# A change to a kernel

A Trainium2 kernel in raw Bass. Each change is traced through the code before it is run; then its result is given, and at the end why.

## The inputs

The reference program's inputs, by name, type and shape:

~~~text
x: float32 [2, 256, 512]
ctx_4096: float32 [2, 512, 512]
L0_attn_Wq: float32 [512, 4096]
L0_attn_bq: float32 [4096]
L0_attn_Wk: float32 [512, 4096]
L0_attn_bk: float32 [4096]
L0_attn_Wv: float32 [512, 4096]
L0_attn_bv: float32 [4096]
L0_attn_Wo: float32 [4096, 512]
L0_attn_bo: float32 [512]
L0_attn_gq: float32 [4096]
L0_attn_gk: float32 [4096]
L0_xattn_x1_scale: float32 [1]
L0_xattn_x1_zp: float32 [1]
L0_xattn_x2_scale: float32 [1]
L0_xattn_x2_zp: float32 [1]
L0_ffn_base_W: float32 [512, 512]
L0_ffn_base_b: float32 [512]
L0_ffn_router_W: float32 [15, 512]
L0_ffn_router_b: float32 [15]
L0_ffn_A: float32 [8, 16, 512]
L0_ffn_B: float32 [8, 512, 16]
L0_ffn_expert_map: int32 [15]
~~~

## The kernel

This version passes the check below. Parts that the changes do not touch are left out, as marked.

~~~python
from contextlib import ExitStack
import concourse.bass as bass
from concourse import mybir
F32 = mybir.dt.float32
F32R = mybir.dt.float32r
BF16 = mybir.dt.bfloat16
I32 = mybir.dt.int32
ALU = mybir.AluOpType
ACT = mybir.ActivationFunctionType
AX = mybir.AxisListType
P = 128
B, S, D = 2, 256, 512
T = B * S
NT = T // P
NC = D // P
SKV = 512
NH, DH = 32, 128
NP = NH // 2
NS = 2 * NH
PW = 2 * DH
INNER = NH * DH
NE, RK, NR = 8, 16, 15
RA = P + NR + 1
EPS_LN, EPS_RMS = 1e-5, 1e-6
ROUND = 12582912.0
MID = 128.0
QMIN, QMAX = 0.0, 255.0
U1 = 2 * NH
def decoder_layer(nc, x, ctx_t, wk, wq, wv, wo, bk, bq, bv, bo, gk, gq, qscal, ra_w, base_b, router_b, bm_w,
                  expert_map, out):
    st = ExitStack()
    with st:
        def sem(name):
            return st.enter_context(nc.semaphore(name))
        def bank(name, shape, dt=F32):
            return st.enter_context(nc.psum_tensor(name, shape, dt))
        base = (nc.sbuf_base + 63) // 64 * 64
        top = [base]
        def place(name, shape, dt, at=None):
            size = {F32: 4, F32R: 4, BF16: 2, I32: 4}[dt]
            for n in shape[1:]:
                size *= n
            if at is None:
                at = top[0]
                top[0] += (size + 31) // 32 * 32
            return nc.alloc_sbuf_tensor_at(name, shape, dt, offset=at), at
        def here(name, shape, dt, at=None):
            return place(name, shape, dt, at)[0]
        xnt_hi = here("xnt_hi", [P, NC, T], F32R)
        xnt_lo = here("xnt_lo", [P, NC, T], F32R)
        k_all, k_at = place("k_all", [P, NH, T], F32)
        q_all, q_at = place("q_all", [P, NH, T], F32)
        v_hi, vh_at = place("v_hi", [P, 2, NT, PW], F32R)
        v_lo, vl_at = place("v_lo", [P, 2, NT, PW], F32R)
        k_hi, kh_at = place("k_hi", [P, T], F32R)
        k_lo, kl_at = place("k_lo", [P, T], F32R)
        q_hi, qh_at = place("q_hi", [P, T], F32R)
        q_lo, ql_at = place("q_lo", [P, T], F32R)
        pt_hi = here("pt_hi", [P, 2, S], F32R)
        pt_lo = here("pt_lo", [P, 2, S], F32R)
        o_hi = here("o_hi", [P, T], F32R)
        o_lo = here("o_lo", [P, T], F32R)
        wo_hi = here("wo_hi", [P, D], F32R)
        wo_lo = here("wo_lo", [P, D], F32R)
        raw, raw_at = place("raw", [P, 4, 512], F32)
        probs = here("probs", [P, 2, 2, S], F32, raw_at + 2 * 2048)
        w_hi = here("w_hi", [P, 2, NC * PW], F32R)
        w_lo = here("w_lo", [P, 2, NC * PW], F32R)
        ident = here("ident", [P, P], F32)
        ident_b = here("ident_b", [P, P], BF16)
        bk_c = here("bk_c", [P, NH], F32)
        bq_c = here("bq_c", [P, NH], F32)
        bv_c = here("bv_c", [P, NH], F32)
        g_c = here("g_c", [P, NH], F32)
        gq_c = here("gq_c", [P, NH], F32)
        mhalf = here("mhalf", [P, NT], F32)
        ssq = here("ssq", [P, NT], F32)
        rk_t = here("rk_t", [P, NT], F32)
        rq_t = here("rq_t", [P, NT], F32)
        nmax = here("nmax", [P, 2, 2], F32)
        nbias = here("nbias", [P, 2, 2], F32)
        rsum = here("rsum", [P, 2, 2], F32)
        rinv = here("rinv", [P, 2, 2], F32)
        stats = here("stats", [P, NT, 6], F32)
        mv = here("mv", [P, NT, 2], F32)
        vare = here("vare", [P, NT], F32)
        rstd = here("rstd", [P, NT], F32)
        sc = here("sc", [P, 8], F32)
        assert top[0] <= nc.sbuf_usable_end, (top[0], nc.sbuf_usable_end)
        half = NT * PW * 4
        acc_k = here("acc_k", [P, T], F32, vh_at + half)
        acc_q = here("acc_q", [P, T], F32, vh_at + half + 2048)
        rkb = here("rkb", [P, T], F32, vl_at + half)
        diag = here("diag", [P, NT, P], F32, vl_at + half + 2048)
        square = here("square", [P, 2, T], F32, vl_at)
        ones = here("ones", [P, P], F32, ql_at)
        xin = here("xin", [P, NT, D], F32, q_at + (NH - NT) * T * 4)
        KS = T * 4
        x_res = here("x_res", [P, NT, D], F32, k_at)
        ctx_f = here("ctx_f", [P, B * NC, SKV], F32, k_at + 4 * KS)
        ctx_q = here("ctx_q", [P, B * NC, SKV], BF16, k_at + 12 * KS)
        ra_f = here("ra_f", [P, NC * RA], F32, k_at + 16 * KS)
        bm_f = here("bm_f", [P, D], F32, k_at + 18 * KS)
        bo_b = here("bo_b", [P, D], F32, k_at + 19 * KS)
        bb_b = here("bb_b", [P, D], F32, k_at + 20 * KS)
        rb_b = here("rb_b", [P, NR], F32, k_at + 21 * KS)
        em_i = here("em_i", [P, NR], I32, k_at + 21 * KS + 64)
        qs_b = here("qs_b", [P, 4], F32, k_at + 21 * KS + 128)
# ... lines 109 to 127 left out
        ra_hi = here("ra_hi", [P, NC * RA], F32R, vh_at)
        ra_lo = here("ra_lo", [P, NC * RA], F32R, vl_at)
        bm_hi = here("bm_hi", [P, D], F32R, kh_at)
        bm_lo = here("bm_lo", [P, D], F32R, kl_at)
        hwt_hi = here("hwt_hi", [P, NT, P], F32R, qh_at)
        hwt_lo = here("hwt_lo", [P, NT, P], F32R, ql_at)
        acc = [bank(f"acc{t}", [P, D]) for t in range(NT)]
        p_v = bank("p_v", [P, 2, PW])
# ... lines 136 to 150 left out
        xt_lo = sem("xt_lo")
        w_hi_done = sem("w_hi_done")
        w_lo_dve = sem("w_lo_dve")
        w_lo_pool = sem("w_lo_pool")
        proj_ready = sem("proj_ready")
        squared = sem("squared")
        summed = sem("summed")
        ssq_ready = sem("ssq_ready")
        ssq_out = sem("ssq_out")
        rms_pow = sem("rms_pow")
        diag_made = sem("diag_made")
        rkb_ready = sem("rkb_ready")
        rkb_out = sem("rkb_out")
        k_normed = sem("k_normed")
        kq_hi = sem("kq_hi")
        kq_lo = sem("kq_lo")
        scores_ready = sem("scores_ready")
# ... lines 168 to 179 left out
        v_hi_done = sem("v_hi_done")
        v_lo_done = sem("v_lo_done")
# ... lines 182 to 214 left out
        def head(a, h):
            return a[:, bass.ds(h, 1), :].rearrange("p a t -> p (a t)")
        def column(a, h):
            return a[:, bass.ds(h, 1)]
        def parts(n):
            return [w[:, n, 0:NC * DH].rearrange("p (c n) -> p c n", c=NC) for w in (w_hi, w_lo)]
        def pair_parts(n):
            return [w[:, n, :].rearrange("p (c n) -> p c n", c=NC) for w in (w_hi, w_lo)]
        block = st.enter_context(nc.Block())
        @block.sync
        def _(sp):
            for t in range(NT):
                sp.dma_start(xin[:, t, :], x[t]).then_inc(x_landed[t], 16)
            for r in range(4):
                sp.dma_start(raw[:, r, :], wk[r]).then_inc(w_landed[r], 16)
            for dst, src in ((bk_c, bk), (bq_c, bq), (bv_c, bv), (g_c, gk), (gq_c, gq)):
                sp.dma_start(dst[:], src).then_inc(const_landed, 16)
            def load_heads(w, i, before):
                for r in range(4):
                    sp.wait_ge(w_lo_dve, before + 4 * i + r - 3)
                    sp.dma_start(raw[:, r, :], w[bass.ds(4 * i + r, 1)].rearrange("a p n -> (a p) n")
                                 ).then_inc(w_landed[r], 16)
            with sp.Fori(1, NH // 4) as i:
                load_heads(wk, i, 0)
            with sp.Fori(0, NH // 4) as i:
                load_heads(wq, i, NH)
            def load_wv(pair, c, n):
                sp.dma_start(raw[:, n, :], wv[bass.ds(2 * pair + c, 1)].rearrange("a p n -> (a p) n")
                             ).then_inc(w_landed[n], 16)
            def load_wo(h):
                sp.dma_start(raw[:, 1, :], wo[bass.ds(h, 1)].rearrange("a p n -> (a p) n")
                             ).then_inc(w_landed[1], 16)
            for n in range(4):
                if n < 2:
                    sp.wait_ge(w_lo_dve, U1 - 3 + n)
                else:
                    sp.wait_ge(w_lo_pool, n - 1)
                load_wv(n // 2, n % 2, n % 2)
            def pair_loads(p):
                for j in range(4):
                    sp.wait_ge(w_lo_pool, 4 * p + j + 3)
                    if j % 2:
                        load_wo(2 * p + j // 2)
                    else:
                        load_wv(p + 2, j // 2, 0)
            with sp.Fori(0, 12) as p:
                pair_loads(p)
            sp.wait_ge(scores_ready, 2 * 22)
            sp.dma_start(qs_b[:], qscal.partition_broadcast(P)).then_inc(tail_landed[0], 16)
            sp.dma_start(ctx_f[:], ctx_t).then_inc(tail_landed[1], 16)
            sp.dma_start(ra_f[:], ra_w).then_inc(tail_landed[2], 16)
            sp.dma_start(bo_b[:], bo.partition_broadcast(P)).then_inc(tail_landed[3], 16)
            for t in range(NT):
                sp.dma_start(x_res[:, t, :], x[t]).then_inc(tail_landed[3], 16)
            sp.dma_start(bm_f[:], bm_w).then_inc(tail_landed[4], 16)
            sp.dma_start(bb_b[:], base_b.partition_broadcast(P)).then_inc(tail_landed[5], 16)
            sp.dma_start(rb_b[:], router_b.partition_broadcast(P)).then_inc(tail_landed[6], 16)
            sp.dma_start(em_i[:], expert_map.partition_broadcast(P)).then_inc(tail_landed[7], 16)
            with sp.Fori(12, NP) as p:
                pair_loads(p)
            for t in range(NT):
                sp.wait_ge(t_out, t + 1)
                sp.dma_start(out[t], xn[:, t, :]).then_inc(stored, 16)
            sp.wait_ge(stored, 16 * NT)
        def quant_product(pe, t):
            b = t // 2
# ... lines 281 to 292 left out
        def low_rank(pe, t):
# ... lines 294 to 296 left out
            hi = ra_hi[:].rearrange("p (c n) -> p c n", c=NC)
            lo = ra_lo[:].rearrange("p (c n) -> p c n", c=NC)
            tt = slice(t * P, (t + 1) * P)
            dst = acc[t][:, 0:RA]
            for c in range(NC):
                pe.matmul(dst, xnt_hi[:, c, tt], hi[:, c, :], start=(c == 0), stop=False)
                pe.matmul(dst, xnt_hi[:, c, tt], lo[:, c, :], start=False, stop=False)
                mm = pe.matmul(dst, xnt_lo[:, c, tt], hi[:, c, :], start=False, stop=(c == NC - 1))
            mm.then_inc(t_ra, 1)
        def base_out(pe, t):
            tt = slice(t * P, (t + 1) * P)
            if t == 0:
                pe.wait_ge(w_lo_pool, NS + 4)
                pe.wait_ge(t_x2, NT)
            for g in range(2):
                hi, lo = pair_parts(g)
                dst = p_flat[t][:, g * PW:(g + 1) * PW]
                for c in range(NC):
                    pe.matmul(dst, xnt_hi[:, c, tt], hi[:, c, :], start=(g == 0 and c == 0), stop=False,
                              skip_group_check=True)
                    pe.matmul(dst, xnt_hi[:, c, tt], lo[:, c, :], start=False, stop=False, skip_group_check=True)
                    pe.matmul(dst, xnt_lo[:, c, tt], hi[:, c, :], start=False, stop=False, skip_group_check=True)
        @block.tensor
        def _(pe):
            pe.wait_ge(consts_made, 1)
# ... lines 322 to 326 left out
            def project(i, r, before):
                u = before + 4 * i + r
                n = r % 2
                pe.wait_ge(w_lo_dve, u + 1)
                if not (isinstance(u, int) and u < 2):
                    pe.wait_ge(squared, u - 1)
                hi, lo = parts(n)
                for c in range(NC):
                    pe.matmul(acc[n][:], hi[:, c, :], xnt_hi[:, c, :], start=(c == 0), stop=False)
                    pe.matmul(acc[n][:], lo[:, c, :], xnt_hi[:, c, :], start=False, stop=False)
                    mm = pe.matmul(acc[n][:], hi[:, c, :], xnt_lo[:, c, :], start=False, stop=(c == NC - 1))
                mm.then_inc(proj_ready, 1)
            def sum_squares(sums, dst, n):
                pe.wait_ge(summed, n)
                for t in range(NT):
                    mm = pe.matmul(dst[:, t:t + 1], sums[:, t * P:(t + 1) * P], ones[:, 0:1],
                                   start=True, stop=True)
                mm.then_inc(ssq_ready, 1)
            pe.wait_ge(xt_lo, NT)
            for r in range(4):
                project(0, r, 0)
            with pe.Fori(1, NH // 4) as i:
                for r in range(4):
                    project(i, r, 0)
# ... lines 351 to 353 left out
            pe.wait_ge(diag_made, NT)
            pe.matmul(p_flat[1], ones[:], diag[:].rearrange("p t n -> p (t n)"), start=True, stop=True
                      ).then_inc(rkb_ready, 1)
            project(0, 2, NH)
            project(0, 3, NH)
            with pe.Fori(1, NH // 4) as i:
                for r in range(4):
                    project(i, r, NH)
            def scores(h, b):
                s = 2 * h + b
                if b == 0:
                    pe.wait_ge(kq_lo, 2 * h + 2)
                if not (isinstance(s, int) and s == 0):
                    pe.wait_ge(exp_done, 2 * s)
                kb = slice(b * S, (b + 1) * S)
                for a in range(2):
                    qa = slice(b * S + a * P, b * S + (a + 1) * P)
                    pe.matmul(p_s[:, a, :], q_hi[:, qa], k_hi[:, kb], start=True, stop=False)
                    pe.matmul(p_s[:, a, :], q_lo[:, qa], k_hi[:, kb], start=False, stop=False)
                    mm = pe.matmul(p_s[:, a, :], q_hi[:, qa], k_lo[:, kb], start=False, stop=True)
                mm.then_inc(scores_ready, 1)
            def transpose_probs(s, b):
                pe.wait_ge(p_normed, s + 1)
                for m in range(2):
                    for a in range(2):
                        mm = pe.transpose(p_t[:, m, a * P:(a + 1) * P],
                                          probs[:, b, a, m * P:(m + 1) * P], ident[:])
                mm.then_inc(pt_ready, 1)
            def v_tile(pair, t, par, split):
                if t == 0:
                    pe.wait_ge(w_lo_pool, split)
                e = 2 * pair + t // 2
                if t % 2 == 0 and not (isinstance(e, int) and e == 0):
                    pe.wait_ge(v_lo_done, e)
                hi, lo = pair_parts(par)
                tt = slice(t * P, (t + 1) * P)
                for c in range(NC):
                    pe.matmul(p_v[:, t % 2, :], xnt_hi[:, c, tt], hi[:, c, :], start=(c == 0), stop=False)
                    pe.matmul(p_v[:, t % 2, :], xnt_hi[:, c, tt], lo[:, c, :], start=False, stop=False)
                    mm = pe.matmul(p_v[:, t % 2, :], xnt_lo[:, c, tt], hi[:, c, :], start=False,
                                   stop=(c == NC - 1))
                if t % 2:
                    mm.then_inc(v_ready, 1)
            def project_out(h, b, first, last):
                if b == 0:
                    pe.wait_ge(o_lo_done, h + 1)
                    pe.wait_ge(w_lo_pool, 2 * h + 6)
                for t in (2 * b, 2 * b + 1):
                    tt = slice(t * P, (t + 1) * P)
                    pe.matmul(acc[t][:], o_hi[:, tt], wo_hi[:], start=first, stop=False, skip_group_check=True)
                    pe.matmul(acc[t][:], o_lo[:, tt], wo_hi[:], start=False, stop=False, skip_group_check=True)
                    mm = pe.matmul(acc[t][:], o_hi[:, tt], wo_lo[:], start=False, stop=last,
                                   skip_group_check=True)
                if b == 1:
                    mm.then_inc(wo_used, 1)
            def probs_v(h, hin, b, par):
                s = 2 * h + b
                pe.wait_ge(pt_lo_done, s + 1)
                for m in range(2):
                    cols = slice(hin * DH, (hin + 1) * DH)
                    vh, vl = v_hi[:, par, 2 * b + m, cols], v_lo[:, par, 2 * b + m, cols]
                    dst = p_o[:, b * S:(b + 1) * S]
                    pe.matmul(dst, vh, pt_hi[:, m, :], start=(m == 0), stop=False)
                    pe.matmul(dst, vl, pt_hi[:, m, :], start=False, stop=False)
                    mm = pe.matmul(dst, vh, pt_lo[:, m, :], start=False, stop=(m == 1))
                mm.then_inc(pv_done, 1)
            def pair(p, par, first=False, last=False):
                for j in range(4):
                    b = j % 2
                    h = 2 * p + j // 2
                    s = 2 * h + b
                    if not (last and j == 3):
                        scores(h + b, 1 - b)
                    transpose_probs(s, b)
                    if not last:
                        v_tile(p + 1, j, 1 - par, 4 if first else 4 * p + 3)
                    if not (first and j < 2):
                        project_out(h - 1, b, first=(first and j >= 2), last=False)
                    if j == 0:
                        pe.wait_ge(v_lo_done, 2 * p + 2)
                    probs_v(h, j // 2, b, par)
            pe.wait_ge(squared, U1)
            v_tile(0, 0, 0, 2)
            v_tile(0, 1, 0, 2)
            sum_squares(acc_q, p_flat[2], U1)
            scores(0, 0)
            v_tile(0, 2, 0, 2)
            v_tile(0, 3, 0, 2)
            pe.wait_ge(ssq_out, 2)
            pair(0, 0, first=True)
            with pe.Fori(0, (NP - 2) // 2) as i:
                pair(2 * i + 1, 1)
                pair(2 * i + 2, 0)
            pair(NP - 1, 1, last=True)
            project_out(NH - 1, 0, False, True)
            project_out(NH - 1, 1, False, True)
            pe.wait_ge(t_ones, 1)
            for b in range(B):
                pe.wait_ge(t_ctxq, 2 * (b + 1))
                for c in range(NC):
# ... lines 454 to 488 left out
        def _(act):
            for t in range(NT):
                act.wait_ge(xt_ready, t + 1)
                act.copy(xnt_hi[:, :, t * P:(t + 1) * P], acc[t][:].rearrange("p (c n) -> p c n", c=NC)
                         ).then_inc(xt_hi, 1)
            def weights_hi(i, r, before, landed):
                u = before + 4 * i + r
                act.wait_ge(w_landed[r], 16 * (landed + i + 1))
                if not (isinstance(u, int) and u < 2):
                    act.wait_ge(proj_ready, u - 1)
                act.copy(w_hi[:, r % 2, 0:NC * DH], raw[:, r, :]).then_inc(w_hi_done, 1)
            def take(i, r, before, dst, bias):
                u = before + 4 * i + r
                act.wait_ge(proj_ready, u + 1)
                if not (isinstance(u, int) and u < 2):
                    act.wait_ge(summed, u - 1)
                h = 4 * i + r
                act.activation(head(dst, h), acc[r % 2][:], ACT.Identity, bias=column(bias, h))
                act.activation(square[:, r % 2, :], acc[r % 2][:], ACT.Square, bias=column(bias, h)
                               ).then_inc(squared, 1)
            act.wait_ge(const_landed, 16 * 5)
            weights_hi(0, 0, 0, 0)
            for r in range(3):
                weights_hi(0, r + 1, 0, 0)
                take(0, r, 0, k_all, bk_c)
            with act.Fori(1, NH // 4) as i:
                weights_hi(i, 0, 0, 0)
                take(i - 1, 3, 0, k_all, bk_c)
                for r in range(3):
                    weights_hi(i, r + 1, 0, 0)
                    take(i, r, 0, k_all, bk_c)
            weights_hi(0, 0, NH, NH // 4)
            take(NH // 4 - 1, 3, 0, k_all, bk_c)
            for r in range(3):
                weights_hi(0, r + 1, NH, NH // 4)
                take(0, r, NH, q_all, bq_c)
            with act.Fori(1, NH // 4) as i:
                weights_hi(i, 0, NH, NH // 4)
                take(i - 1, 3, NH, q_all, bq_c)
                for r in range(3):
                    weights_hi(i, r + 1, NH, NH // 4)
                    take(i, r, NH, q_all, bq_c)
            def pair_weights_hi(n, buf, half_, landed):
                act.wait_ge(w_landed[n], 16 * (NH // 2 + landed))
                act.copy(w_hi[:, buf, half_ * 512:(half_ + 1) * 512], raw[:, n, :]).then_inc(w_hi_done, 1)
            def split_k_hi(h):
                act.copy(k_hi[:], head(k_all, h)).then_inc(kq_hi, 1)
            def split_q_hi(h):
                act.copy(q_hi[:], head(q_all, h)).then_inc(kq_hi, 1)
            def v_half_hi(pair, e, par):
                act.wait_ge(v_ready, 2 * pair + e + 1)
                act.copy(v_hi[:, par, 2 * e:2 * e + 2, :], p_v[:]).then_inc(v_hi_done, 1)
            def exps(h, b):
                s = 2 * h + b
                act.wait_ge(nb_done, s + 1)
                for a in range(2):
                    act.activation(probs[:, b, a, :], p_s[:, a, :], ACT.Exp, bias=nbias[:, b, a:a + 1],
                                   scale=rq_t[:, 2 * b + a:2 * b + a + 1], accum_out=rsum[:, b, a:a + 1]
                                   ).then_inc(exp_done, 1)
            act.wait_ge(proj_ready, U1 - 1)
            pair_weights_hi(0, 0, 0, 1)
            pair_weights_hi(1, 0, 1, 1)
            take(NH // 4 - 1, 3, NH, q_all, bq_c)
            act.wait_ge(k_normed, NH)
            split_k_hi(0)
            act.wait_ge(squared, U1)
            split_q_hi(0)
            pair_weights_hi(0, 1, 0, 2)
            v_half_hi(0, 0, 0)
            pair_weights_hi(1, 1, 1, 2)
            v_half_hi(0, 1, 0)
            exps(0, 0)
            def pair(p, par, last=False):
                for j in range(4):
                    b = j % 2
                    h = 2 * p + j // 2
                    s = 2 * h + b
                    if b == 0 and not (isinstance(h, int) and h == 0):
                        act.wait_ge(pv_done, 2 * h)
                        act.activation(o_hi[:], p_o[:], ACT.Identity, bias=column(bv_c, h - 1)
                                       ).then_inc(o_hi_done, 1)
                    if b == 0 and not (last and j == 2):
                        act.wait_ge(scores_ready, 2 * h + 2)
                        split_k_hi(h + 1)
                        split_q_hi(h + 1)
                    act.wait_ge(pt_ready, s + 1)
                    act.copy(pt_hi[:], p_t[:]).then_inc(pt_hi_done, 1)
                    if not (last and j == 3):
                        exps(h + b, 1 - b)
                    if b == 1 and not last:
                        v_half_hi(p + 1, j // 2, 1 - par)
                    if b == 1:
                        act.wait_ge(w_landed[1], 16 * (NH // 2 + 3 + 2 * p + j // 2))
                        if not (isinstance(h, int) and h == 0):
                            act.wait_ge(wo_used, h)
                        act.copy(wo_hi[:], raw[:, 1, :]).then_inc(w_hi_done, 1)
                    else:
                        pair_weights_hi(0, par, j // 2, 3 + 2 * p + j // 2)
            pair(0, 0)
            with act.Fori(0, (NP - 2) // 2) as i:
                pair(2 * i + 1, 1)
                pair(2 * i + 2, 0)
            pair(NP - 1, 1, last=True)
            act.wait_ge(pv_done, NS)
            act.activation(o_hi[:], p_o[:], ACT.Identity, bias=bv_c[:, NH - 1:NH]).then_inc(o_hi_done, 1)
            act.wait_ge(tail_landed[2], 16)
# ... lines 595 to 617 left out
        def _(pool):
            made = sem("made")
            pool.memset(ident[:], 0.0).then_inc(made, 1)
            pool.memset(mhalf[:], -0.5).then_inc(made, 1)
            pool.memset(ones[:], 1.0).then_inc(made, 1)
            pool.memset(acc_k[:], 0.0).then_inc(made, 1)
            pool.memset(acc_q[:], 0.0).then_inc(made, 1)
# ... lines 625 to 633 left out
            def add_square(i, r, before, sums):
                u = before + 4 * i + r
                pool.wait_ge(squared, u + 1)
                if not (isinstance(u, int) and u == 0):
                    pool.wait_ge(summed, u)
                pool.tensor_tensor(sums[:], sums[:], square[:, r % 2, :], ALU.add).then_inc(summed, 1)
            for r in range(4):
                add_square(0, r, 0, acc_k)
            with pool.Fori(1, NH // 4) as i:
                for r in range(4):
                    add_square(i, r, 0, acc_k)
            pool.wait_ge(ssq_out, 1)
            pool.tensor_tensor(rk_t[:], ssq[:], mhalf[:], ALU.pow).then_inc(rms_pow, 1)
            for r in range(4):
                add_square(0, r, NH, acc_q)
            with pool.Fori(1, NH // 4) as i:
                for r in range(4):
                    add_square(i, r, NH, acc_q)
            def chunk_lo(dst, hi, slot, n):
                pool.wait_ge(w_hi_done, U1 + n + 1)
                pool.tensor_tensor(dst, raw[:, slot, :], hi, ALU.subtract).then_inc(w_lo_pool, 1)
            def pair_chunk_lo(buf, half_, slot, n):
                cols = slice(half_ * 512, (half_ + 1) * 512)
                chunk_lo(w_lo[:, buf, cols], w_hi[:, buf, cols], slot, n)
            def split_kq_lo(h):
                pool.wait_ge(kq_hi, 2 * h + 1)
                pool.tensor_tensor(k_lo[:], head(k_all, h), k_hi[:], ALU.subtract).then_inc(kq_lo, 1)
                pool.wait_ge(kq_hi, 2 * h + 2)
                pool.tensor_tensor(q_lo[:], head(q_all, h), q_hi[:], ALU.subtract).then_inc(kq_lo, 1)
            pair_chunk_lo(0, 0, 0, 0)
            pair_chunk_lo(0, 1, 1, 1)
            pool.wait_ge(ssq_ready, 2)
            split_kq_lo(0)
            pool.wait_ge(ssq_out, 2)
            pool.tensor_tensor(rq_t[:], ssq[:], mhalf[:], ALU.pow).then_inc(rms_pow, 1)
            pair_chunk_lo(1, 0, 0, 2)
            pair_chunk_lo(1, 1, 1, 3)
            def pair(p, par, last=False):
                for j in range(4):
                    h = 2 * p + j // 2
                    if j % 2 == 0 and not (last and j == 2):
                        split_kq_lo(h + 1)
                    if j % 2:
                        chunk_lo(wo_lo[:], wo_hi[:], 1, 4 + 4 * p + j)
                    else:
                        pair_chunk_lo(par, j // 2, 0, 4 + 4 * p + j)
            pair(0, 0)
            with pool.Fori(0, (NP - 2) // 2) as i:
                pair(2 * i + 1, 1)
                pair(2 * i + 2, 0)
            pair(NP - 1, 1, last=True)
            pool.memset(ones_b[:], 1.0).then_inc(t_ones, 1)
            pool.wait_ge(t_hi, 1)
            pool.tensor_tensor(ra_lo[:], ra_f[:], ra_hi[:], ALU.subtract).then_inc(t_lo, 1)
            pool.wait_ge(t_hi, 2)
            pool.tensor_tensor(bm_lo[:], bm_f[:], bm_hi[:], ALU.subtract).then_inc(t_lo, 1)
            for t in range(2 * NT):
                pool.wait_ge(t_var, t + 1)
# ... lines 692 to 694 left out
        def _(dve):
            links = 0
            def link(ins):
                nonlocal links
                links += 1
                ins.then_inc(chain, 1)
                dve.wait_ge(chain, links)
            def variance(src, t, ready):
                link(dve.bn_stats(stats[:, t, :], src))
                link(dve.bn_aggr(mv[:, t, :], stats[:, t, :]))
                dve.tensor_scalar(vare[:, t:t + 1], mv[:, t, 1:2], EPS_LN, None, ALU.add).then_inc(ready, 1)
            for t in range(NT):
                dve.wait_ge(x_landed[t], 16)
                variance(xin[:, t, :], t, ln_var)
                if t >= 1:
                    dve.wait_ge(gpow, t)
                    dve.tensor_scalar(xin[:, t - 1, :], xin[:, t - 1, :], mv[:, t - 1, 0:1], rstd[:, t - 1:t],
                                      ALU.subtract, ALU.mult).then_inc(ln_done, 1)
            dve.wait_ge(gpow, NT)
            dve.tensor_scalar(xin[:, NT - 1, :], xin[:, NT - 1, :], mv[:, NT - 1, 0:1], rstd[:, NT - 1:NT],
                              ALU.subtract, ALU.mult).then_inc(ln_done, 1)
            for t in range(NT):
                dve.wait_ge(xt_hi, t + 1)
                tt = slice(t * P, (t + 1) * P)
                dve.tensor_tensor(xnt_lo[:, :, tt], acc[t][:].rearrange("p (c n) -> p c n", c=NC),
                                  xnt_hi[:, :, tt], ALU.subtract).then_inc(xt_lo, 1)
            def weights_lo(i, r, before):
                dve.wait_ge(w_hi_done, before + 4 * i + r + 1)
                n = r % 2
                dve.tensor_tensor(w_lo[:, n, 0:NC * DH], raw[:, r, :], w_hi[:, n, 0:NC * DH], ALU.subtract
                                  ).then_inc(w_lo_dve, 1)
            def norm_k(i, r):
                h = 4 * i + r
                dve.scalar_tensor_tensor(out=head(k_all, h), in0=head(k_all, h), scalar=column(g_c, h),
                                         in1=rkb[:], op0=ALU.mult, op1=ALU.mult).then_inc(k_normed, 1)
            for r in range(4):
                weights_lo(0, r, 0)
            dve.wait_ge(const_landed, 16 * 5)
            link(dve.scalar_tensor_tensor(out=g_c[:], in0=g_c[:], scalar=float(DH) ** -0.5, in1=gq_c[:],
                                          op0=ALU.mult, op1=ALU.mult))
            with dve.Fori(1, NH // 4) as i:
                for r in range(4):
                    weights_lo(i, r, 0)
            def mean_squares(src, n):
                dve.wait_ge(ssq_ready, n)
                dve.tensor_scalar(ssq[:], src[:, 0:NT], 1.0 / INNER, EPS_RMS, ALU.mult, ALU.add
                                  ).then_inc(ssq_out, 1)
# ... lines 742 to 751 left out
            for r in range(4):
                norm_k(0, r)
            with dve.Fori(1, NH // 4) as i:
                for r in range(4):
                    weights_lo(i, r, NH)
                    norm_k(i, r)
            def slot_max(h, b):
                s = 2 * h + b
                dve.wait_ge(scores_ready, s + 1)
                dve.tensor_reduce(nmax[:, b, :], p_s[:], AX.X, ALU.max, negate=True).then_inc(max_done, 1)
                dve.wait_ge(max_done, s + 1)
                dve.tensor_tensor(nbias[:, b, :], nmax[:, b, :], rq_t[:, 2 * b:2 * b + 2], ALU.mult
                                  ).then_inc(nb_done, 1)
            def slot_norm(h, b):
                s = 2 * h + b
                dve.wait_ge(exp_done, 2 * s + 2)
                dve.reciprocal(rinv[:, b, :], rsum[:, b, :]).then_inc(rinv_done, 1)
                dve.wait_ge(rinv_done, s + 1)
                dve.tensor_scalar(probs[:, b, 0, :], probs[:, b, 0, :], rinv[:, b, 0:1], None, ALU.mult)
                dve.tensor_scalar(probs[:, b, 1, :], probs[:, b, 1, :], rinv[:, b, 1:2], None, ALU.mult
                                  ).then_inc(p_normed, 1)
            def v_half_lo(pair, e, par):
                dve.wait_ge(v_hi_done, 2 * pair + e + 1)
                dve.tensor_tensor(v_lo[:, par, 2 * e:2 * e + 2, :], p_v[:], v_hi[:, par, 2 * e:2 * e + 2, :],
                                  ALU.subtract).then_inc(v_lo_done, 1)
            def out_lo(h):
                dve.wait_ge(o_hi_done, h + 1)
                dve.scalar_tensor_tensor(out=o_lo[:], in0=p_o[:], scalar=column(bv_c, h), in1=o_hi[:],
                                         op0=ALU.add, op1=ALU.subtract).then_inc(o_lo_done, 1)
            mean_squares(p_flat[2], 2)
            v_half_lo(0, 0, 0)
            dve.wait_ge(rms_pow, 2)
            slot_max(0, 0)
            v_half_lo(0, 1, 0)
            slot_norm(0, 0)
            def pair(p, par, last=False, extra=None):
                for j in range(4):
                    b = j % 2
                    h = 2 * p + j // 2
                    s = 2 * h + b
                    end = last and j == 3
                    if not end:
                        slot_max(h + b, 1 - b)
                    if b == 0 and not (isinstance(h, int) and h == 0):
                        out_lo(h - 1)
                    dve.wait_ge(pt_hi_done, s + 1)
                    dve.tensor_tensor(pt_lo[:], p_t[:], pt_hi[:], ALU.subtract).then_inc(pt_lo_done, 1)
                    if not end:
                        slot_norm(h + b, 1 - b)
                    if b == 1 and not last:
                        v_half_lo(p + 1, j // 2, 1 - par)
                    if extra:
                        extra(j)
            def quantise_ctx(j):
                a = slice(2 * j, 2 * j + 2)
                c = ctx_f[:, a, :]
                link(dve.tensor_scalar(c, c, qc[:, 1:2], qs_b[:, 3:4], ALU.mult, ALU.add))
                link(dve.tensor_scalar(c, c, QMIN, QMAX, ALU.max, ALU.min))
                dve.tensor_scalar(ctx_q[:, a, :], c, ROUND, ROUND + MID, ALU.add, ALU.subtract).then_inc(t_ctxq, 1)
            pair(0, 0)
            with dve.Fori(0, (NP - 2) // 2) as i:
                pair(2 * i + 1, 1)
                pair(2 * i + 2, 0)
            dve.wait_ge(tail_landed[0], 16)
            link(dve.reciprocal(qc[:, 0:1], qs_b[:, 0:1]))
# ... lines 817 to 821 left out
            dve.wait_ge(tail_landed[1], 16)
            pair(NP - 1, 1, last=True, extra=quantise_ctx)
            out_lo(NH - 1)
            dve.wait_ge(tail_landed[3], 16 * (NT + 1))
# ... lines 826 to 833 left out
            def normalise(t, n):
                dve.wait_ge(t_pow, n)
                dve.tensor_scalar(xn[:, t, :], x_res[:, t, :], mv[:, t, 0:1], rstd[:, t:t + 1],
                                  ALU.subtract, ALU.mult).then_inc(t_xn, 1)
            def quantise(t):
                dve.wait_ge(t_lin, t + 1)
                link(dve.tensor_scalar(xn[:, t, :], xn[:, t, :], QMIN, QMAX, ALU.max, ALU.min))
                dve.tensor_scalar(q1[:, t, :], xn[:, t, :], ROUND, ROUND + MID, ALU.add, ALU.subtract
                                  ).then_inc(t_q1, 1)
            for t in range(NT):
# ... lines 844 to 872 left out
            for t in range(NT):
                dve.wait_ge(t_x3hi, t + 1)
                tt = slice(t * P, (t + 1) * P)
                dve.tensor_tensor(xnt_lo[:, :, tt], acc[t][:].rearrange("p (c n) -> p c n", c=NC),
                                  xnt_hi[:, :, tt], ALU.subtract).then_inc(t_x3lo, 1)
            for t in range(NT):
                link(dve.tensor_tensor(x_res[:, t, :], x_res[:, t, :], bb_b[:], ALU.add))
# ... lines 880 to 906 left out
def kernel(**inputs):
# ... lines 908 to 911 left out
    def per_head(w):
        return np.ascontiguousarray(w.reshape(NC, P, NH, DH).transpose(2, 1, 0, 3)).reshape(NH, P, NC * DH)
    def per_pair(w):
        n = w.shape[1] // PW
        t = w.reshape(2, 2, P, n, PW).transpose(3, 0, 2, 1, 4)
        return np.ascontiguousarray(t).reshape(2 * n, P, 2 * PW)
    def columns(v):
        return np.ascontiguousarray(v.reshape(NH, DH).T)
# ... lines 920 to 944 left out
    args = [nc.dram_tensor(k, v.shape, mybir.dt.from_np(v.dtype), kind="ExternalInput").ap()
            for k, v in arrays.items()]
    y = nc.dram_tensor("out_y", (NT, P, D), F32, kind="ExternalOutput").ap()
# ... lines 948 to 951 left out
~~~

## The check

Each version is built for the chip and then run in the instruction-level simulator with its race detector on. The run must end, and the outputs must be finite and agree with the reference within bounds. A version can fail by a data race, a semaphore race, a deadlock, NaN or inf, wrong values, a read of memory that it has not written, or a refusal by the build. The simulator fills memory that was never written with NaN and refuses most reads of bytes that still belong to an earlier tile. The race detector takes semaphore waits and drains, with what follows from them, as order. Queue order serves between TensorE's matmuls and transposes, except in the row-tile case below; on another engine it does not order a compute instruction's write after an earlier compute instruction's read, whatever the distance. It also counts as data races, when nothing orders them, two engines on one PSUM bank and 32-partition quadrant, reads included; two matmuls from different row tiles of one tiling mode into one bank and quadrant; and two Pool instructions in which different Q7 cores both read or both write the same 16 partitions, the cores being counted from each operand's start partition. A wait on an engine's compute instruction covers its earlier compute instructions. Most reads of SBUF or PSUM bytes last written under another tensor's name are refused, padding included.

## Change 1, to the kernel above

~~~diff
--- before.py
+++ after.py
@@ -68,6 +68,7 @@
         w_lo = here("w_lo", [P, 2, NC * PW], F32R)
         ident = here("ident", [P, P], F32)
         ident_b = here("ident_b", [P, P], BF16)
+        ones = here("ones", [P, P], F32)
         bk_c = here("bk_c", [P, NH], F32)
         bq_c = here("bq_c", [P, NH], F32)
         bv_c = here("bv_c", [P, NH], F32)
@@ -93,7 +94,6 @@
         rkb = here("rkb", [P, T], F32, vl_at + half)
         diag = here("diag", [P, NT, P], F32, vl_at + half + 2048)
         square = here("square", [P, 2, T], F32, vl_at)
-        ones = here("ones", [P, P], F32, ql_at)
         xin = here("xin", [P, NT, D], F32, q_at + (NH - NT) * T * 4)
         KS = T * 4
         x_res = here("x_res", [P, NT, D], F32, k_at)
@@ -245,19 +245,20 @@
                 sp.dma_start(raw[:, 1, :], wo[bass.ds(h, 1)].rearrange("a p n -> (a p) n")
                              ).then_inc(w_landed[1], 16)
             for n in range(4):
-                if n < 2:
-                    sp.wait_ge(w_lo_dve, U1 - 3 + n)
-                else:
-                    sp.wait_ge(w_lo_pool, n - 1)
+                sp.wait_ge(w_lo_dve, U1 - 3 + n if n < 2 else U1 + n - 1)
                 load_wv(n // 2, n % 2, n % 2)
             def pair_loads(p):
                 for j in range(4):
-                    sp.wait_ge(w_lo_pool, 4 * p + j + 3)
+                    if isinstance(p, int) and j < 2:
+                        sp.wait_ge(w_lo_dve, U1 + 3 + j)
+                    else:
+                        sp.wait_ge(w_lo_pool, 4 * p + j - 1)
                     if j % 2:
                         load_wo(2 * p + j // 2)
                     else:
                         load_wv(p + 2, j // 2, 0)
-            with sp.Fori(0, 12) as p:
+            pair_loads(0)
+            with sp.Fori(1, 12) as p:
                 pair_loads(p)
             sp.wait_ge(scores_ready, 2 * 22)
             sp.dma_start(qs_b[:], qscal.partition_broadcast(P)).then_inc(tail_landed[0], 16)
@@ -306,7 +307,7 @@
         def base_out(pe, t):
             tt = slice(t * P, (t + 1) * P)
             if t == 0:
-                pe.wait_ge(w_lo_pool, NS + 4)
+                pe.wait_ge(w_lo_pool, NS)
                 pe.wait_ge(t_x2, NT)
             for g in range(2):
                 hi, lo = pair_parts(g)
@@ -379,9 +380,9 @@
                         mm = pe.transpose(p_t[:, m, a * P:(a + 1) * P],
                                           probs[:, b, a, m * P:(m + 1) * P], ident[:])
                 mm.then_inc(pt_ready, 1)
-            def v_tile(pair, t, par, split):
+            def v_tile(pair, t, par, by, split):
                 if t == 0:
-                    pe.wait_ge(w_lo_pool, split)
+                    pe.wait_ge(by, split)
                 e = 2 * pair + t // 2
                 if t % 2 == 0 and not (isinstance(e, int) and e == 0):
                     pe.wait_ge(v_lo_done, e)
@@ -397,7 +398,7 @@
             def project_out(h, b, first, last):
                 if b == 0:
                     pe.wait_ge(o_lo_done, h + 1)
-                    pe.wait_ge(w_lo_pool, 2 * h + 6)
+                    pe.wait_ge(w_lo_pool, 2 * h + 2)
                 for t in (2 * b, 2 * b + 1):
                     tt = slice(t * P, (t + 1) * P)
                     pe.matmul(acc[t][:], o_hi[:, tt], wo_hi[:], start=first, stop=False, skip_group_check=True)
@@ -426,19 +427,21 @@
                         scores(h + b, 1 - b)
                     transpose_probs(s, b)
                     if not last:
-                        v_tile(p + 1, j, 1 - par, 4 if first else 4 * p + 3)
+                        if first:
+                            v_tile(p + 1, j, 1 - par, w_lo_dve, U1 + 4)
+                        else:
+                            v_tile(p + 1, j, 1 - par, w_lo_pool, 4 * p - 1)
                     if not (first and j < 2):
                         project_out(h - 1, b, first=(first and j >= 2), last=False)
                     if j == 0:
                         pe.wait_ge(v_lo_done, 2 * p + 2)
                     probs_v(h, j // 2, b, par)
-            pe.wait_ge(squared, U1)
-            v_tile(0, 0, 0, 2)
-            v_tile(0, 1, 0, 2)
+            v_tile(0, 0, 0, w_lo_dve, U1 + 2)
+            v_tile(0, 1, 0, w_lo_dve, U1 + 2)
+            scores(0, 0)
             sum_squares(acc_q, p_flat[2], U1)
-            scores(0, 0)
-            v_tile(0, 2, 0, 2)
-            v_tile(0, 3, 0, 2)
+            v_tile(0, 2, 0, w_lo_dve, U1 + 2)
+            v_tile(0, 3, 0, w_lo_dve, U1 + 2)
             pe.wait_ge(ssq_out, 2)
             pair(0, 0, first=True)
             with pe.Fori(0, (NP - 2) // 2) as i:
@@ -507,27 +510,25 @@
                 act.activation(square[:, r % 2, :], acc[r % 2][:], ACT.Square, bias=column(bias, h)
                                ).then_inc(squared, 1)
             act.wait_ge(const_landed, 16 * 5)
-            weights_hi(0, 0, 0, 0)
-            for r in range(3):
-                weights_hi(0, r + 1, 0, 0)
-                take(0, r, 0, k_all, bk_c)
+            for r in range(2):
+                weights_hi(0, r, 0, 0)
+            for r in range(2, 4):
+                weights_hi(0, r, 0, 0)
+                take(0, r - 2, 0, k_all, bk_c)
             with act.Fori(1, NH // 4) as i:
-                weights_hi(i, 0, 0, 0)
-                take(i - 1, 3, 0, k_all, bk_c)
-                for r in range(3):
-                    weights_hi(i, r + 1, 0, 0)
-                    take(i, r, 0, k_all, bk_c)
-            weights_hi(0, 0, NH, NH // 4)
-            take(NH // 4 - 1, 3, 0, k_all, bk_c)
-            for r in range(3):
-                weights_hi(0, r + 1, NH, NH // 4)
-                take(0, r, NH, q_all, bq_c)
+                for r in range(4):
+                    weights_hi(i, r, 0, 0)
+                    take(i if r >= 2 else i - 1, (r - 2) % 4, 0, k_all, bk_c)
+            for r in range(4):
+                weights_hi(0, r, NH, NH // 4)
+                if r < 2:
+                    take(NH // 4 - 1, r + 2, 0, k_all, bk_c)
+                else:
+                    take(0, r - 2, NH, q_all, bq_c)
             with act.Fori(1, NH // 4) as i:
-                weights_hi(i, 0, NH, NH // 4)
-                take(i - 1, 3, NH, q_all, bq_c)
-                for r in range(3):
-                    weights_hi(i, r + 1, NH, NH // 4)
-                    take(i, r, NH, q_all, bq_c)
+                for r in range(4):
+                    weights_hi(i, r, NH, NH // 4)
+                    take(i if r >= 2 else i - 1, (r - 2) % 4, NH, q_all, bq_c)
             def pair_weights_hi(n, buf, half_, landed):
                 act.wait_ge(w_landed[n], 16 * (NH // 2 + landed))
                 act.copy(w_hi[:, buf, half_ * 512:(half_ + 1) * 512], raw[:, n, :]).then_inc(w_hi_done, 1)
@@ -545,14 +546,15 @@
                     act.activation(probs[:, b, a, :], p_s[:, a, :], ACT.Exp, bias=nbias[:, b, a:a + 1],
                                    scale=rq_t[:, 2 * b + a:2 * b + a + 1], accum_out=rsum[:, b, a:a + 1]
                                    ).then_inc(exp_done, 1)
+            act.wait_ge(k_normed, 1)
+            split_k_hi(0)
+            act.wait_ge(squared, NH + 1)
+            split_q_hi(0)
             act.wait_ge(proj_ready, U1 - 1)
             pair_weights_hi(0, 0, 0, 1)
             pair_weights_hi(1, 0, 1, 1)
+            take(NH // 4 - 1, 2, NH, q_all, bq_c)
             take(NH // 4 - 1, 3, NH, q_all, bq_c)
-            act.wait_ge(k_normed, NH)
-            split_k_hi(0)
-            act.wait_ge(squared, U1)
-            split_q_hi(0)
             pair_weights_hi(0, 1, 0, 2)
             v_half_hi(0, 0, 0)
             pair_weights_hi(1, 1, 1, 2)
@@ -660,14 +662,8 @@
                 pool.tensor_tensor(k_lo[:], head(k_all, h), k_hi[:], ALU.subtract).then_inc(kq_lo, 1)
                 pool.wait_ge(kq_hi, 2 * h + 2)
                 pool.tensor_tensor(q_lo[:], head(q_all, h), q_hi[:], ALU.subtract).then_inc(kq_lo, 1)
-            pair_chunk_lo(0, 0, 0, 0)
-            pair_chunk_lo(0, 1, 1, 1)
-            pool.wait_ge(ssq_ready, 2)
-            split_kq_lo(0)
             pool.wait_ge(ssq_out, 2)
             pool.tensor_tensor(rq_t[:], ssq[:], mhalf[:], ALU.pow).then_inc(rms_pow, 1)
-            pair_chunk_lo(1, 0, 0, 2)
-            pair_chunk_lo(1, 1, 1, 3)
             def pair(p, par, last=False):
                 for j in range(4):
                     h = 2 * p + j // 2
@@ -778,8 +774,20 @@
                 dve.wait_ge(o_hi_done, h + 1)
                 dve.scalar_tensor_tensor(out=o_lo[:], in0=p_o[:], scalar=column(bv_c, h), in1=o_hi[:],
                                          op0=ALU.add, op1=ALU.subtract).then_inc(o_lo_done, 1)
+            def first_pairs_lo(n):
+                dve.wait_ge(w_hi_done, U1 + n + 1)
+                cols = slice(n % 2 * 512, n % 2 * 512 + 512)
+                dve.tensor_tensor(w_lo[:, n // 2, cols], raw[:, n % 2, :], w_hi[:, n // 2, cols], ALU.subtract
+                                  ).then_inc(w_lo_dve, 1)
+            dve.wait_ge(kq_hi, 2)
+            dve.tensor_tensor(k_lo[:], k_all[:, 0, :], k_hi[:], ALU.subtract).then_inc(kq_lo, 1)
+            dve.tensor_tensor(q_lo[:], q_all[:, 0, :], q_hi[:], ALU.subtract).then_inc(kq_lo, 1)
+            first_pairs_lo(0)
+            first_pairs_lo(1)
+            first_pairs_lo(2)
+            v_half_lo(0, 0, 0)
             mean_squares(p_flat[2], 2)
-            v_half_lo(0, 0, 0)
+            first_pairs_lo(3)
             dve.wait_ge(rms_pow, 2)
             slot_max(0, 0)
             v_half_lo(0, 1, 0)
~~~

### Trace

1. The hunks, in order.
- `ones` leaves `ql_at` (the bytes of `q_lo`) for its own 512 bytes.
- SP: the `wv` loads and the first two loads of `pair_loads(0)` wait on `w_lo_dve`. Later `w_lo_pool` counts fall by 4.
- PE: `base_out`, `v_tile` and `project_out` get new counts. `wait_ge(squared, U1)` goes, and `scores(0, 0)` moves before `sum_squares`.
- ACT: `take` lags `weights_hi` by two units, and the splits of head 0 move ahead of the first `wv` chunks.
- Pool: four chunk splits, `wait_ge(ssq_ready, 2)` and `split_kq_lo(0)` go.
- DVE: gains `k_lo`, `q_lo` and `first_pairs_lo`. `v_half_lo(0, 0, 0)` moves before `mean_squares`.

2. Space. In bytes per partition: xnt 16384, k and q 131072, v 16384, k/q splits 8192, pt 4096, o 4096, wo 4096, raw 8192, w 16384. That is 208896. ident, ident_b and ones add 1280, the columns 640, and the small tiles 480 (4×32, 4×32, 96, 32, 64, 32). The total is 211296. The Trainium skill's SBUF page gives about 208 KiB usable, 212992, so 1696 bytes remain less `nc.sbuf_base`, whose value is not printed. No refusal can be shown.

3. Could the new `ones` be unwritten when read? Pool still runs `pool.memset(ones[:], 1.0)` under that name, and PE starts with `pe.wait_ge(consts_made, 1)`; the lines linking the two are left out, but the memset itself is unchanged. The early DVE write of `q_lo` no longer lands on `ones`, which `sum_squares(acc_q, ...)` still reads later. This is what the move is for.

4. SP counts.
- n=0 waits for 61, which is `weights_lo` of unit 60, the last reader of slot 0. n=1 waits for 62.
- n=2 waits for 65 (`first_pairs_lo(0)`), n=3 for 66.
- `pair_loads(0)`: j=0 waits for 67, j=1 for 68, j=2 for `w_lo_pool` 1, j=3 for 2. Pool's first chunk is now n=4 and makes `w_lo_pool` 1, freeing slot 0.
- p=1, j=0 waits for 3, the chunk of p=0, j=2. The last, p=15, j=3, waits for 62 of 64.
`base_out` waits for 64, the full count. `project_out(h)` waits for 2h+2, its `wo_lo` chunk. For p=1, `v_tile` waits for 3, and for p=7 for 27, both chunks of its pair. The counts agree.

5. Does the two-unit lag in `take` block? ACT runs `weights_hi(u)`, needing `proj_ready` u-1 (project u-2), then `take(u-2)`. PE's project u needs `squared` u-1, which is `take(u-2)`, and `w_lo_dve` u+1. For u=2: projects 0 and 1 need no `take`, `weights_hi(2)` follows project 0, and `take(0)` then frees acc[0]. For u=33: it needs project 31, then `take(31)`, on which the K sum depends. At the end `weights_hi(63)` and `take(61)` leave units 62 and 63 for the two explicit takes. No cycle is visible; lines 351 to 353 of PE and 742 to 751 of DVE are left out.

6. First `wv` halves. `pair_weights_hi(0, 0, 0, 1)` overwrites w_hi[:,0] after `proj_ready` 63, so project 62 has read it. w_hi[:,1] is overwritten after `take` of unit 63 waited for `proj_ready` 64. DVE writes `w_lo` after `w_hi_done` U1+n+1, which carries the wait for its buffer. These are ordered.

7. Head 0 split. ACT waits for `k_normed` 1 and `squared` 33, covering k_all[:,0] and q_all[:,0]. DVE waits for `kq_hi` 2. `kq_lo` now has two incrementers: could PE's wait for 2 be met by Pool? Pool's first increment needs `kq_hi` 3, which ACT gives after `scores_ready` 2, and PE issues those scores after `kq_lo` 2. The increments are ordered.

8. DVE/ACT/PE start of the pairs. DVE chunks 0 and 1 let `v_tile(0, 0)` go (66); its v_ready 1 gives `v_hi_done` 1, then `v_half_lo(0, 0, 0)` gives `v_lo_done` 1 for `v_tile(0, 2)`. `sum_squares` only needs Pool. There is no cycle here either.

9. The bytes written by the moved `v_half_lo(0, 0, 0)`. `square = here("square", [P, 2, T], F32, vl_at)` shares its address with `v_lo`. v_lo[:,0,0:2,:] is 2×256×4 = 2048 bytes from `vl_at`, exactly square[:,0,:] (512×4). Pool reads those bytes last in `add_square` of unit 62 (r=2), after `squared` 63, and increments `summed` to 63.

10. What orders that Pool read before the DVE write? Formerly `mean_squares(p_flat[2], 2)` stood first: `ssq_ready` 2 comes from `sum_squares`, which waits for `summed` 64. Now the write needs only:
- `v_hi_done` 1, from ACT's `v_half_hi(0, 0, 0)`, which waits for `v_ready` 1;
- `v_ready` 1, from `v_tile(0, 1)`, which PE issues before `scores(0, 0)` and `sum_squares`, with `w_lo_dve` 66 as its wait;
- ACT's earlier waits, of which `take` of unit 63 asks `summed` ≥ 62. That covers Pool's unit 61 only.

11. Could another chain carry `summed` 63? SP's loads wait on `w_lo_dve`, fed by DVE. `kq_hi` and `w_hi_done` come from ACT. Pool's splits that once gave `w_lo_pool` and `kq_lo` before this point are removed, so its only signal late enough is `summed`, and its first waiter for 63 or more is `sum_squares`, after `v_ready` 1. Even the removed `wait_ge(squared, U1)` would have ordered ACT's writes, not Pool's read. The read of `square[:, 0, :]` by Pool and the write of `v_lo` by DVE are unordered.

12. The second half, square[:,1], is written by `v_half_lo(0, 1, 0)` after `mean_squares`, so `summed` 64 covers it. rkb, diag, acc_k and acc_q lie in parity 1 and are overwritten only in pair 0, after `ssq_out` 2 is required by PE.

13. Weighing. Counts, operands and progress hold in the printed lines. The one fault is the missing order between Pool's last read of square[:,0] and DVE's first `v_lo` write. In time Pool may well finish first, so values may be right, but the detector goes by semaphore order, which is absent on every schedule. A data race is forecast.

Verdict before the run: it fails with a data race (chance of passing: 5 in 100).

### Result

The version failed with a data race.

~~~text
RaceCondition: Single-core race (core 0)
WRITE(v_lo_54) without proper synchronization with prior op READ(square_94) which is Pool instruction #80, but this WRITE is only synchronized with Pool instructions through #79.
Prior Instruction I-2403 :  PL TensorTensor wait:S[summed]>=R[Pool_tmp_2394] out=[dt.float32@acc_q_91_set:[[512, 128], [1, 512]]] in=[dt.float32@acc_q_91_set:[[512, 128], [1, 512]], dt.float32@square_94_set:[[1024, 128], [1, 512]]] op=AluOpType.add  update:S[summed]++1
Current Instruction I-2780 : DVE TensorTensor wait:S[v_hi_done]>=1 out=[dt.float32r@v_lo_54_set:[[2048, 128], [1, 512]]] in=[dt.float32@p_v_set:[[512, 128], [1, 512]], dt.float32r@v_hi_53_set:[[2048, 128], [1, 512]]] op=AluOpType.subtract  update:S[v_lo_done]++1
~~~

## Trying a fix

Steps 9 to 11 found it: Pool instruction #80 is `add_square` of unit 62, whose increment makes `summed` 63. The DVE write of `v_lo_54`, held only by `v_hi_done` 1, is ordered through #79, unit 61. DVE itself must wait for `summed` 63.

~~~diff
--- before.py
+++ after.py
@@ -786,4 +786,5 @@
             first_pairs_lo(1)
             first_pairs_lo(2)
+            dve.wait_ge(summed, U1 - 1)
             v_half_lo(0, 0, 0)
             mean_squares(p_flat[2], 2)
~~~

`summed` 63 covers Pool's last read of `square[:, 0, :]`, so the first `v_lo` write is ordered. `summed` 64 follows 63 on Pool, so no semaphore race arises. Pool needs only `squared` 63 here, given by ACT before `v_half_hi(0, 0, 0)`, so no cycle forms. The early `v_half_lo` stays ahead of `mean_squares`. The other half still rests on `summed` 64. What remains is a hidden fault in left-out lines or the unprinted space total. Chance of passing: 88 in 100.

The patched version passed the check.

The run confirms that `summed` 63 orders the read and closes no cycle; the patched version was not run on a chip. The patch cures the fault. With it `v_half_lo(0, 0, 0)` follows Pool's unit 62, though not `sum_squares`. "DVE itself must wait" is too strict: the same wait on ACT ahead of `v_half_hi(0, 0, 0)` would carry the order through `v_hi_done` 1. "Pool needs only `squared` 63" leaves out `summed` 62, which Pool raises itself.

## Why change 1 failed

The deciding rule, from the check, is that a read and a later write of the same bytes on different engines need an order that follows from semaphore waits or drains.

The passing kernel had three guards. `mean_squares(p_flat[2], 2)` stood before `v_half_lo(0, 0, 0)`, and its `ssq_ready` 2 follows `sum_squares`, which waits for `summed` 64. `v_tile(0, 0, 0, 2)` also waited for `w_lo_pool` 2, from Pool chunks that follow every `add_square`. SP's load n=2 waited for `w_lo_pool` 1, and ACT's `pair_weights_hi(0, 1, 0, 2)`, ahead of `v_half_hi(0, 0, 0)`, waited for that load. The change removed all three.

The Trainium skill's architecture page calls engines independent processors and unsynced access to the same memory a real hazard. A late Pool read would therefore spoil the Q sum of squares on a chip too; how often is not run.

The trace in hindsight. The forecast was right. Steps 9 and 10 decided it.

Two details of step 11 are false. "its first waiter for 63 or more is `sum_squares`": Pool's own `add_square` of unit 63 waits for `summed` 63; `sum_squares` is the first on another engine. "once gave `w_lo_pool` and `kq_lo` before this point": `split_kq_lo(0)` followed `pool.wait_ge(ssq_ready, 2)`, so nothing put it before the old `v_half_lo(0, 0, 0)`; of the two, only `w_lo_pool` was such a guard.

Step 8 has a slip too, which does not affect its conclusion: `v_tile(0, 0)` raises no `v_ready`; `v_tile(0, 1)` does, as step 10 says.

The first run settles the space question that step 2 left open with the unprinted `nc.sbuf_base`: the version was built. Steps 3 and 5 rested partly on left-out lines; the patched version keeps those parts and passed.

To carry over. When a change moves a write earlier, removes a wait or hands an engine's work to another, list every buffer whose bytes the write overlaps and find what orders its last reads and writes before the new write. A removed wait may have ordered them as a side effect.
